# A change to a kernel

A Trainium2 kernel in Tile. Each change is traced through the code before it is run; then its result is given, and at the end why.

## The inputs

From the reference program:

~~~python
kernel_name = 'mk_macaron_d1_jaxref_r4_d3e0fe'
_drawn_inputs = setup_inputs
def setup_inputs(seed: int=0):
    np.random.seed(seed)
    _w = jnp.asarray
    def _L0_attn_setup():
        import jax, jax.numpy as jnp
        import numpy as np
        B_SZ, T, D_IN, H = (8, 256, 256, 256)
        key = jax.random.key(seed)
        ks = jax.random.split(key, 9)
        lim_u = 1.0 / np.sqrt(D_IN)
        return {'x': jax.random.normal(ks[0], (B_SZ, T, D_IN), dtype=jnp.float32), 'W_u': jax.random.uniform(ks[1], (H, D_IN), jnp.float32, -lim_u, lim_u), 'b_u': jax.random.uniform(ks[2], (H,), jnp.float32, -lim_u, lim_u), 'W_g': jax.random.uniform(ks[3], (H, D_IN), jnp.float32, -lim_u, lim_u), 'b_g': jax.random.uniform(ks[4], (H,), jnp.float32, -lim_u, lim_u), 'A': jnp.eye(H, dtype=jnp.float32) * 0.6, 'Bm': jax.random.normal(ks[5], (H, H), dtype=jnp.float32), 'Cm': jax.random.normal(ks[6], (H, H), dtype=jnp.float32), 'D': jax.random.normal(ks[7], (H,), dtype=jnp.float32)}
    _L0_attn_in = _L0_attn_setup()
    def _L0_ffn_setup():
        import math
        import jax, jax.numpy as jnp
        from jax import lax
        import numpy as np
        E = 16
        K = 2
        CF = 1.25
        key = jax.random.key(seed)
        k0, k1, k2, k3, k4 = jax.random.split(key, 5)
        B, S, D, H = (2, 512, 256, 256)
        scale = 0.02
        return {'x': jax.random.normal(k0, (B, S, D), dtype=jnp.float32), 'router_w': jax.random.normal(k1, (D, E), dtype=jnp.float32) * scale, 'gate_w': jax.random.normal(k2, (E, D, H), dtype=jnp.float32) * scale, 'up_w': jax.random.normal(k3, (E, D, H), dtype=jnp.float32) * scale, 'down_w': jax.random.normal(k4, (E, H, D), dtype=jnp.float32) * scale}
    _L0_ffn_in = _L0_ffn_setup()
    _d = {'L0_attn_x': _L0_attn_in['x'], 'L0_attn_W_u': _L0_attn_in['W_u'], 'L0_attn_b_u': _L0_attn_in['b_u'], 'L0_attn_W_g': _L0_attn_in['W_g'], 'L0_attn_b_g': _L0_attn_in['b_g'], 'L0_attn_A': _L0_attn_in['A'], 'L0_attn_Bm': _L0_attn_in['Bm'], 'L0_attn_Cm': _L0_attn_in['Cm'], 'L0_attn_D': _L0_attn_in['D'], 'L0_ffn_router_w': _L0_ffn_in['router_w'], 'L0_ffn_gate_w': _L0_ffn_in['gate_w'], 'L0_ffn_up_w': _L0_ffn_in['up_w'], 'L0_ffn_down_w': _L0_ffn_in['down_w']}
    _x0 = _d['L0_attn_x']
    _d['L0_attn_x'] = jax.random.normal(jax.random.fold_in(jax.random.key(seed), 1), (4, 2048, 256), dtype=_x0.dtype)
    del _x0
    return _d
def setup_inputs(seed=0):
    import zlib
    import numpy as np
    out = dict(_drawn_inputs(seed))
    spreads = {}
    factors = {'L0_attn_b_g': 3.414,
     'L0_attn_D': 3.651,
     'L0_ffn_router_w': 8.0,
     'L0_ffn_gate_w': 8.0,
     'L0_ffn_up_w': 8.0,
     'L0_ffn_down_w': 8.0}
    for name, (base, spread) in spreads.items():
        noise = np.random.default_rng([zlib.crc32(name.encode()), seed]).standard_normal(out[name].shape)
        drawn = base * np.exp(spread * noise) if base else spread * noise
        out[name] = jnp.asarray(drawn.astype(out[name].dtype))
    for name, factor in factors.items():
        out[name] = (out[name] * factor).astype(out[name].dtype)
    return out
~~~

## The kernel

This version passes the check below.

~~~python
from contextlib import ExitStack, nullcontext
import concourse.bass as bass
import concourse.tile as tile
from concourse import mybir
from concourse._compat import with_exitstack
from concourse.masks import make_identity, make_upper_triangular
F32 = mybir.dt.float32
I32 = mybir.dt.int32
AF = mybir.ActivationFunctionType
ALU = mybir.AluOpType
AX = mybir.AxisListType
PSUM = bass.MemoryType.PSUM
DRAM = bass.MemoryType.DRAM
P = 128
D = 256
KC = D // P
E = 16
K = 2
NTOK = 8192
GT = 8
NG = NTOK // (GT * P)
NT = NTOK // P
CAPACITY = 1280
REGION = NTOK + P
NB = (NTOK * K + E * (P - 1)) // P
PER_GROUP = GT * K
EPS = 1e-5
C_TOK, C_EXP, C_W = D, D + 1, D + 3
ROW = D + 8
BATCH = 4
T = NTOK // BATCH
L = 32
NC = T // L
NS = BATCH * NC
SUB = 512
def over_last(ap, n):
    return ap.unsqueeze(len(ap.shape)).to_broadcast([*ap.shape, n])
def over_first(ap, n):
    return ap.unsqueeze(1).to_broadcast([ap.shape[0], n, *ap.shape[1:]])
def window(g):
    first = max(0, PER_GROUP * g - (E - 1))
    return first, (NB if g == NG else PER_GROUP * (g + 1) - (E - 1))
def only_after(tc, group, ins, after):
    for a in after:
        tc.add_manual_dep(
            ins,
            a.name,
            mybir.DependencyInfo(mybir.DependencyClass.Sync, mybir.DependencyReason.DATA),
            reason="rows in common",
        )
    tc.declare_no_dep(ins, group=group, keep=list(after), reason="no rows in common")
    tc.add_to_no_dep_group(group, ins)
@with_exitstack
def macaron_kernel(ctx: ExitStack, tc: tile.TileContext, t: dict, out: bass.AP):
    nc = tc.nc
    const = ctx.enter_context(tc.tile_pool(name="const", bufs=1))
    dram = ctx.enter_context(tc.tile_pool(name="dram", bufs=1, space=DRAM))
    def by_group(rows):
        return rows.rearrange("(g j p) d -> g p j d", j=GT, p=P)
    x_in = by_group(t["x"].flatten_outer_dims())
    mid = dram.tile([NTOK + P, D], F32, name="mid")
    ident = const.tile([P, P], F32, name="ident")
    make_identity(nc, ident)
    before = const.tile([P, P], F32, name="before")
    make_upper_triangular(nc, before, val=1.0, diag=False)
    ones = const.tile([P, P], F32, name="ones")
    nc.vector.memset(ones, 1.0)
    rev = const.tile([P, E], F32, name="rev")
    padio = const.tile([P, E], F32, name="padio")
    blk = const.tile([P, NB + 1], F32, name="blk")
    spare = const.tile([P, 1], I32, name="spare")
    dummy = const.tile([P, 1], I32, name="dummy")
    tri = const.tile([P, E, E], F32, name="tri")
    nc.gpsimd.iota(spare, pattern=[[0, 1]], base=NTOK, channel_multiplier=1)
    nc.gpsimd.iota(dummy, pattern=[[0, 1]], base=E * REGION, channel_multiplier=1)
    tok = const.tile([P, NT], I32, name="tok")
    nc.gpsimd.iota(tok, pattern=[[P, NT]], base=0, channel_multiplier=1)
    with tc.tile_pool(name="count", bufs=1) as cp:
        for dst, step, base, by_p in ((rev, -1, E, 0), (padio, REGION, 0, 1), (blk, 1, 0, 0)):
            i = cp.tile(list(dst.shape), I32, name="i")
            nc.gpsimd.iota(i, pattern=[[step, dst.shape[1]]], base=base, channel_multiplier=by_p)
            nc.vector.tensor_copy(dst, i)
        up = cp.tile([P, E], F32, name="up")
        nc.vector.tensor_scalar(up, rev, -1.0, float(E), ALU.mult, ALU.add)
        nc.vector.tensor_tensor(tri, over_first(up, E), over_last(up, E), ALU.is_le)
    pad = const.tile([P, ROW], F32, name="pad")
    nc.vector.memset(pad, 0.0)
    nc.vector.memset(pad[:, C_EXP : C_EXP + K], -1.0)
    nc.vector.tensor_copy(pad[:, C_TOK : C_TOK + 1].bitcast(I32), spare)
    rw = const.tile([P, KC, E], F32, name="rw")
    nc.scalar.dma_start(rw, t["router_w"].rearrange("(k p) e -> p k e", p=P))
    def load_experts(pool):
        w_gu = pool.tile([P, E, KC, 2, D], F32, name="w_gu")
        w_dn = pool.tile([P, E, KC, D], F32, name="w_dn")
        for e in range(0, E, 4):
            s = slice(e, e + 4)
            for n, w in enumerate(("gate_w", "up_w")):
                nc.scalar.dma_start(
                    w_gu[:, s, :, n, :].rearrange("p e k h -> p (e k) h"),
                    t[w][s].rearrange("e (k p) h -> p (e k) h", p=P),
                )
            nc.scalar.dma_start(
                w_dn[:, s].rearrange("p e k h -> p (e k) h"),
                t["down_w"][s].rearrange("e (k p) h -> p (e k) h", p=P),
            )
        return w_gu, w_dn
    def norm_stats(pool, xt):
        mv = pool.tile([P, GT, 2], F32, name="mv")
        for j in range(GT):
            st = pool.tile([P, nc.vector.BN_STATS_DIM], F32, name="st")
            nc.vector.bn_stats(st, xt[:, j, :])
            nc.vector.bn_aggr(mv[:, j, :], st)
        ve = pool.tile([P, GT], F32, name="ve")
        nc.vector.tensor_scalar_add(ve, mv[:, :, 1], EPS)
        r = pool.tile([P, GT], F32, name="r")
        ri = r.bitcast(I32)
        nc.vector.tensor_single_scalar(ri, ve.bitcast(I32), 1, ALU.logical_shift_right)
        nc.vector.tensor_scalar(ri, ri, -1.0, float(0x5F3759DF), ALU.mult, ALU.add)
        for _ in range(3):
            q = pool.tile([P, GT], F32, name="q")
            nc.vector.scalar_tensor_tensor(q, r, -0.5, r, ALU.mult, ALU.mult)
            nc.vector.tensor_tensor(q, q, ve, ALU.mult)
            rn = pool.tile([P, GT], F32, name="rn")
            nc.vector.scalar_tensor_tensor(rn, q, 1.5, r, ALU.add, ALU.mult)
            r = rn
        return mv, r
    def normalize(dst, src, mv, r, j):
        nc.vector.tensor_scalar(dst, src, mv[:, j, 0:1], r[:, j : j + 1], ALU.subtract, ALU.mult)
    class Half:
        def __init__(self, f, acc):
            self.f, self.acc = f, acc
            self.x_disp = dram.tile([E * REGION + P, ROW], F32, name=f"x_disp{f}")
            self.scatters = [[] for _ in range(NG + 1)]
            self.sums = []
            self.inits = []
            self.stack = ExitStack()
            enter = self.stack.enter_context
            self.sm = enter(tc.tile_pool(name=f"fsm{f}", bufs=2))
            self.xn = enter(tc.tile_pool(name=f"fxn{f}", bufs=2))
            self.xt = enter(tc.tile_pool(name=f"fxt{f}", bufs=3))
            self.one = enter(tc.tile_pool(name=f"fone{f}", bufs=1))
            self.ps_t = enter(tc.tile_pool(name=f"fpt{f}", bufs=3, space=PSUM))
            self.ps_r = enter(tc.tile_pool(name=f"fpr{f}", bufs=1, space=PSUM))
            self.ps = self.xep = self.wp = None
            self.fe = self.one.tile([P, NB + 1], F32, name="fe")
            self.fr = self.one.tile([P, NB + 1], F32, name="fr")
            nc.vector.memset(self.fe, 0.0)
            nc.vector.memset(self.fr, 0.0)
            self.full = self.one.tile([P, E], F32, name="full0")
            nc.vector.memset(self.full, 0.0)
            self.cum = None
            self.n = None
            self.loads, self.products = [], []
            self.nb = 0
            self.scatter(dummy, pad, 0)
        def scatter(self, idx, src, g):
            i = nc.gpsimd.indirect_dma_start(
                out=self.x_disp[:, :],
                out_offset=bass.IndirectOffsetOnAxis(ap=idx, axis=0),
                in_=src,
                in_offset=None,
            ).ins
            only_after(tc, f"rows{self.f}", i, [])
            self.scatters[g].append(i)
        def group(self, g, xt):
            sm = self.sm
            mv, r = norm_stats(sm, xt)
            xn = self.xn.tile([P, GT, ROW], F32, name="xn")
            lg = self.ps_r.tile([P, GT, E], F32, name="lg")
            nc.vector.memset(xn[:, :, C_W + K :], 0.0)
            nc.vector.tensor_copy(
                xn[:, :, C_TOK].bitcast(I32), tok[:, g * GT : (g + 1) * GT]
            )
            for j in range(GT):
                normalize(xn[:, j, 0:D], xt[:, j, :], mv, r, j)
                pt = self.ps_t.tile([P, KC, P], F32, name="pt")
                for k in range(KC):
                    nc.tensor.transpose(pt[:, k, :], xn[:, j, k * P : (k + 1) * P], ident)
                xj = self.xt.tile([P, KC, P], F32, name="xt")
                nc.scalar.copy(xj, pt)
                for k in range(KC):
                    nc.tensor.matmul(
                        lg[:, j, :], lhsT=xj[:, k, :], rhs=rw[:, k, :], start=k == 0, stop=k == KC - 1
                    )
            top = sm.tile([P, GT, K], F32, name="top")
            sel = sm.tile([P, GT, K], F32, name="sel")
            oh = sm.tile([P, GT, K, E], F32, name="oh")
            rest = lg
            for k in range(K):
                nc.vector.tensor_reduce(top[:, :, k], rest, AX.X, ALU.max)
                eq = sm.tile([P, GT, E], F32, name="eq")
                nc.vector.tensor_tensor(eq, rest, over_last(top[:, :, k], E), ALU.is_equal)
                nc.vector.tensor_tensor(eq, eq, over_first(rev, GT), ALU.mult)
                nc.vector.tensor_reduce(sel[:, :, k], eq, AX.X, ALU.max)
                nc.vector.tensor_tensor(
                    oh[:, :, k, :], over_first(rev, GT), over_last(sel[:, :, k], E), ALU.is_equal
                )
                if k < K - 1:
                    rest = sm.tile([P, GT, E], F32, name="rest")
                    nc.vector.scalar_tensor_tensor(
                        rest, oh[:, :, k, :], -1e30, lg, ALU.mult, ALU.add
                    )
            p = sm.tile([P, GT, E], F32, name="p")
            nc.vector.tensor_tensor(p, lg, over_last(top[:, :, 0], E), ALU.subtract)
            nc.scalar.activation(p, p, AF.Exp)
            rs = sm.tile([P, GT], F32, name="rs")
            nc.vector.tensor_reduce(rs, p, AX.X, ALU.add)
            nc.vector.reciprocal(rs, rs)
            pk = sm.tile([P, GT, K], F32, name="pk")
            nc.vector.tensor_tensor(pk, top, over_last(top[:, :, 0], K), ALU.subtract)
            nc.scalar.activation(pk, pk, AF.Exp)
            nc.vector.scalar_tensor_tensor(pk, pk, 0.5, over_last(rs, K), ALU.mult, ALU.mult)
            cum = sm.tile([P, GT + 1, K * E], F32, name="cum")
            if g == 0:
                nc.vector.memset(cum[:, 0, :], 0.0)
            else:
                nc.vector.tensor_copy(cum[:, 0, :], self.cum[:, GT, :])
            ohf = oh.rearrange("p j k e -> p j (k e)")
            for j in range(GT):
                nc.vector.tensor_tensor(cum[:, j + 1, :], cum[:, j, :], ohf[:, j, :], ALU.add)
            self.cum = cum
            pr = self.ps_r.tile([P, GT, K, E], F32, name="pr")
            prf = pr.rearrange("p j k e -> p (j k e)")
            nc.tensor.matmul(
                prf, lhsT=before, rhs=ohf.rearrange("p j s -> p (j s)"), start=True, stop=False
            )
            nc.tensor.matmul(
                prf,
                lhsT=ones,
                rhs=cum[:, 0:GT, :].rearrange("p j s -> p (j s)"),
                start=False,
                stop=True,
            )
            rk = sm.tile([P, GT, K, E], F32, name="rk")
            nc.scalar.copy(rk, pr)
            both = sm.tile([P, GT, E], F32, name="both")
            nc.vector.tensor_tensor(both, rk[:, :, 0, :], rk[:, :, 1, :], ALU.add)
            m = sm.tile([P, GT, K, E], F32, name="m")
            for k in range(K):
                nc.vector.tensor_tensor(m[:, :, k, :], oh[:, :, k, :], both, ALU.mult)
            pos = sm.tile([P, GT, K], F32, name="pos")
            nc.vector.tensor_reduce(pos, m, AX.X, ALU.add)
            nc.vector.tensor_tensor(rk, rk, oh, ALU.mult)
            mine = sm.tile([P, GT, K], F32, name="mine")
            nc.vector.tensor_reduce(mine, rk, AX.X, ALU.add)
            nc.vector.scalar_tensor_tensor(
                xn[:, :, C_W : C_W + K], mine, float(CAPACITY), pk, ALU.is_lt, ALU.mult
            )
            nc.vector.tensor_scalar(
                xn[:, :, C_EXP : C_EXP + K], sel, -1.0, float(E), ALU.mult, ALU.add
            )
            rowf = sm.tile([P, GT, K], F32, name="rowf")
            nc.vector.scalar_tensor_tensor(rowf, sel, -float(REGION), pos, ALU.mult, ALU.add)
            row = sm.tile([P, GT, K], I32, name="row")
            nc.vector.tensor_scalar_add(row, rowf, float(E * REGION))
            for j in range(GT):
                for k in range(K):
                    self.scatter(row[:, j, k : k + 1], xn[:, j, :], g)
            tot = self.ps_r.tile([P, K * E], F32, name="pr")
            nc.tensor.matmul(tot, lhsT=ones, rhs=cum[:, GT, :], start=True, stop=True)
            cnt = sm.tile([P, K, E], F32, name="cnt")
            nc.scalar.copy(cnt.rearrange("p k e -> p (k e)"), tot)
            n = sm.tile([P, E], F32, name="n")
            nc.vector.tensor_tensor(n, cnt[:, 0, :], cnt[:, 1, :], ALU.add)
            self.n = n
            ni = sm.tile([P, E], I32, name="ni")
            nc.vector.tensor_copy(ni, n)
            nc.vector.tensor_single_scalar(ni, ni, 7, ALU.logical_shift_right)
            full = sm.tile([P, E], F32, name="full")
            nc.vector.tensor_copy(full, ni)
            new = sm.tile([P, E], F32, name="new")
            nc.vector.tensor_tensor(new, full, self.full, ALU.subtract)
            self.list_blocks(g, self.full, new)
            self.full = full
        def list_blocks(self, g, old, new):
            sm = self.sm
            lo = max(0, PER_GROUP * g - (E - 1))
            hi = min(PER_GROUP * (g + 1), NB + 1) if g < NG else NB + 1
            w = hi - lo
            bs = blk[:, lo:hi]
            base = sm.tile([P, 1], F32, name="base")
            nc.vector.tensor_reduce(base, old, AX.X, ALU.add)
            tr = sm.tile([P, E, E], F32, name="tr")
            nc.vector.tensor_tensor(tr, tri, over_first(new, E), ALU.mult)
            end = sm.tile([P, E], F32, name="end")
            nc.vector.tensor_reduce(end, tr, AX.X, ALU.add)
            nc.vector.tensor_scalar(end, end, base[:, 0:1], None, ALU.add)
            q = sm.tile([P, E], F32, name="qb")
            nc.vector.tensor_tensor(q, old, new, ALU.add)
            nc.vector.tensor_tensor(q, q, end, ALU.subtract)
            dq = sm.tile([P, E], F32, name="dq")
            nc.vector.memset(dq[:, E - 1 : E], 0.0)
            nc.vector.tensor_tensor(dq[:, : E - 1], q[:, 1:], q[:, : E - 1], ALU.subtract)
            le = sm.tile([P, w, E], F32, name="le")
            nc.vector.tensor_tensor(le, over_first(end, w), over_last(bs, E), ALU.is_le)
            eb = sm.tile([P, w], F32, name="eb")
            nc.vector.tensor_reduce(eb, le, AX.X, ALU.add)
            nc.vector.tensor_tensor(le, le, over_first(dq, w), ALU.mult)
            mb = sm.tile([P, w], F32, name="mb")
            nc.vector.tensor_reduce(mb, le, AX.X, ALU.add)
            nc.vector.scalar_tensor_tensor(mb, mb, q[:, 0:1], bs, ALU.add, ALU.add)
            row = sm.tile([P, w], F32, name="rowb")
            nc.vector.tensor_scalar_mul(row, eb, float(REGION))
            nc.vector.scalar_tensor_tensor(row, mb, float(P), row, ALU.mult, ALU.add)
            ok = sm.tile([P, w], F32, name="ok")
            nc.vector.tensor_scalar(ok, bs, base[:, 0:1], None, ALU.is_ge)
            nc.vector.scalar_tensor_tensor(
                ok, eb, float(E) - 0.5, ok, ALU.is_lt, ALU.mult
            )
            for dst, src in ((self.fe, eb), (self.fr, row)):
                nc.vector.tensor_tensor(src, src, ok, ALU.mult)
                nc.vector.tensor_tensor(dst[:, lo:hi], dst[:, lo:hi], src, ALU.add)
            if g == NG:
                none = sm.tile([P, w], F32, name="none")
                nc.vector.tensor_scalar(
                    none, bs, end[:, E - 1 : E], float(E * REGION), ALU.is_ge, ALU.mult
                )
                nc.vector.tensor_tensor(
                    self.fr[:, lo:hi], self.fr[:, lo:hi], none, ALU.add
                )
        def end_groups(self):
            sm = self.sm
            padr = sm.tile([P, E], I32, name="padr")
            nc.vector.tensor_tensor(padr, self.n, padio, ALU.add)
            for e in range(E):
                self.scatter(padr[:, e : e + 1], pad, NG)
            new = sm.tile([P, E], F32, name="new")
            nc.vector.scalar_tensor_tensor(
                new, self.full, -float(P), self.n, ALU.mult, ALU.add
            )
            nc.vector.tensor_single_scalar(new, new, 0.5, ALU.is_ge)
            self.list_blocks(NG, self.full, new)
        def open_experts(self, w_gu, w_dn):
            enter = self.stack.enter_context
            f = self.f
            self.w_gu, self.w_dn = w_gu, w_dn
            self.xep = enter(tc.tile_pool(name=f"exe{f}", bufs=6))
            self.wp = enter(tc.tile_pool(name=f"ew{f}", bufs=3))
            self.maps = enter(tc.tile_pool(name=f"em{f}", bufs=2))
            self.ps = enter(tc.tile_pool(name=f"ep{f}", bufs=2, space=PSUM))
            self.ps_o = enter(tc.tile_pool(name=f"eo{f}", bufs=1, space=PSUM))
        def blocks(self, g):
            lo, hi = window(g)
            n = hi - lo
            emap = self.maps.tile([1, n], I32, name="emap")
            rmap = self.maps.tile([1, n], I32, name="rmap")
            eb = self.maps.tile([P, n], F32, name="ebs")
            nc.vector.tensor_copy(emap, self.fe[0:1, lo:hi])
            nc.vector.tensor_copy(rmap, self.fr[0:1, lo:hi])
            nc.vector.tensor_copy(eb, self.fe[:, lo:hi])
            loads, products, wp, ps = self.loads, self.products, self.wp, self.ps
            for b in range(n):
                with tc.issue_after(loads[-4]) if len(loads) >= 4 else nullcontext():
                    row = nc.sync.value_load(rmap[0:1, b : b + 1], min_val=0, max_val=E * REGION)
                with tc.issue_after(products[-2]) if len(products) >= 2 else nullcontext():
                    e = nc.tensor.value_load(emap[0:1, b : b + 1], min_val=0, max_val=E - 1)
                xe = self.xep.tile([P, ROW], F32, name="xe")
                load = nc.sync.dma_start(xe, self.x_disp[bass.ds(row, P), :]).ins
                only_after(tc, f"rows{self.f}", load, sum(self.scatters[: g + 1], []))
                loads.append(load)
                pt = self.ps_t.tile([P, KC, P], F32, name="pt")
                for k in range(KC):
                    nc.tensor.transpose(pt[:, k, :], xe[:, k * P : (k + 1) * P], ident)
                xt = wp.tile([P, KC, P], F32, name="xt")
                nc.scalar.copy(xt, pt)
                wk = wp.tile([P, K], F32, name="wk")
                w = wp.tile([P, 1], F32, name="w")
                nc.vector.scalar_tensor_tensor(
                    wk,
                    xe[:, C_EXP : C_EXP + K],
                    eb[:, b : b + 1],
                    xe[:, C_W : C_W + K],
                    ALU.is_equal,
                    ALU.mult,
                )
                nc.vector.tensor_tensor(w, wk[:, 0:1], wk[:, 1:2], ALU.add)
                gu = ps.tile([P, 2, D], F32, name="gu")
                for k in range(KC):
                    nc.tensor.matmul(
                        gu.rearrange("p n h -> p (n h)"),
                        lhsT=xt[:, k, :],
                        rhs=self.w_gu[:, bass.ds(e, 1), k].rearrange("p a n h -> p (a n h)"),
                        start=k == 0,
                        stop=k == KC - 1,
                    )
                h = wp.tile([P, D], F32, name="h")
                nc.scalar.activation(h, gu[:, 0, :], AF.Silu)
                nc.vector.tensor_tensor(h, h, gu[:, 1, :], ALU.mult)
                pht = self.ps_t.tile([P, KC, P], F32, name="pt")
                for k in range(KC):
                    nc.tensor.transpose(pht[:, k, :], h[:, k * P : (k + 1) * P], ident)
                ht = wp.tile([P, KC, P], F32, name="ht")
                nc.vector.tensor_copy(ht, pht)
                po = self.ps_o.tile([P, D], F32, name="po")
                for k in range(KC):
                    last = nc.tensor.matmul(
                        po,
                        lhsT=ht[:, k, :],
                        rhs=self.w_dn[:, bass.ds(e, 1), k].rearrange("p a d -> p (a d)"),
                        start=k == 0,
                        stop=k == KC - 1,
                    )
                products.append(last.ins)
                ye = wp.tile([P, D], F32, name="ye")
                nc.scalar.mul(ye, po, w[:, 0:1])
                add = nc.gpsimd.indirect_dma_start(
                    out=self.acc[:, :],
                    out_offset=bass.IndirectOffsetOnAxis(
                        ap=xe[:, C_TOK : C_TOK + 1].bitcast(I32), axis=0
                    ),
                    in_=ye,
                    in_offset=None,
                    compute_op=ALU.add,
                ).ins
                new = self.inits[: g + 1] if b == 0 else []
                only_after(tc, f"sums{self.f}", add, self.sums[-1:] + new)
                self.sums.append(add)
        def start_sums(self, g, xt):
            i = nc.sync.dma_start(by_group(self.acc[0:NTOK, :])[g], xt).ins
            only_after(tc, f"sums{self.f}", i, [])
            self.inits.append(i)
        def close(self):
            self.stack.close()
    with tc.tile_pool(name="weights1", bufs=1, side="right") as wpool:
        w_gu, w_dn = load_experts(wpool)
        half1 = Half(1, mid)
        half1.open_experts(w_gu, w_dn)
        xp = half1.stack.enter_context(tc.tile_pool(name="xp", bufs=3))
        for g in range(NG):
            xt = xp.tile([P, GT, D], F32, name="x")
            nc.sync.dma_start(xt, x_in[g])
            half1.start_sums(g, xt)
            half1.group(g, xt)
            if g == NG - 1:
                half1.end_groups()
            if g:
                half1.blocks(g - 1)
        half1.blocks(NG - 1)
        half1.blocks(NG)
        half1.close()
    right = ExitStack()
    xpool = right.enter_context(tc.tile_pool(name="x", bufs=1, side="right"))
    xg = {}
    spool = right.enter_context(tc.tile_pool(name="states", bufs=1, side="right"))
    s_all = spool.tile([P, KC, NTOK], F32, name="s_all")
    def at_step(h, i):
        return s_all[:, h, :].rearrange("p (n i) -> p i n", i=L)[:, i, :]
    awp = right.enter_context(tc.tile_pool(name="aw", bufs=1, side="right"))
    def load_square(name, pool=awp):
        w = pool.tile([P, KC, D], F32, name=name)
        nc.scalar.dma_start(w, t[name].rearrange("(k p) d -> p k d", p=P))
        return w
    cm_t = load_square("Cm_t")
    d_b = awp.tile([P, D], F32, name="d_b")
    nc.scalar.dma_start(d_b, t["D"].partition_broadcast(P))
    with ExitStack() as scan:
        sw = scan.enter_context(tc.tile_pool(name="sw", bufs=1))
        wu_t, wg_t, bm_t = (load_square(n, sw) for n in ("Wu_t", "Wg_t", "Bm_t"))
        bias = {}
        for n in ("b_u", "b_g"):
            bias[n] = sw.tile([P, KC], F32, name=n)
            nc.scalar.dma_start(bias[n], t[n])
        pow_t = {}
        a_t = pow_t[1] = load_square("A_t", sw)
        with ExitStack() as ustack:
            enter = ustack.enter_context
            sm = enter(tc.tile_pool(name="usm", bufs=2))
            xnp = enter(tc.tile_pool(name="uxn", bufs=3))
            big = enter(tc.tile_pool(name="ubig", bufs=1))
            sgp = enter(tc.tile_pool(name="usg", bufs=2))
            pwp = enter(tc.tile_pool(name="upw", bufs=2))
            ps_t = enter(tc.tile_pool(name="upt", bufs=2, space=PSUM))
            ps_u = enter(tc.tile_pool(name="upu", bufs=4, space=PSUM))
            ps_p = enter(tc.tile_pool(name="upp", bufs=2, space=PSUM))
            def times(lhsT, rhs, h, pool, name):
                ps = pool.tile([P, rhs.shape[-1]], F32, name=name)
                for k in range(KC):
                    nc.tensor.matmul(
                        ps,
                        lhsT=lhsT[:, k, h * P : (h + 1) * P],
                        rhs=rhs[:, k, :],
                        start=k == 0,
                        stop=k == KC - 1,
                    )
                return ps
            for g in range(NG):
                xg[g] = xpool.tile([P, GT, D], F32, name=f"x{g}")
                nc.sync.dma_start(xg[g], by_group(mid[0:NTOK, :])[g])
                mv, r = norm_stats(sm, xg[g])
                xt = big.tile([P, KC, GT * P], F32, name="xt")
                for j in range(GT):
                    xn = xnp.tile([P, D], F32, name="xn")
                    normalize(xn, xg[g][:, j, :], mv, r, j)
                    pt = ps_t.tile([P, KC, P], F32, name="pt")
                    for k in range(KC):
                        nc.tensor.transpose(pt[:, k, :], xn[:, k * P : (k + 1) * P], ident)
                    nc.scalar.copy(xt[:, :, j * P : (j + 1) * P], pt)
                subs = [slice(s, s + SUB) for s in range(0, GT * P, SUB)]
                u = big.tile([P, KC, GT * P], F32, name="u")
                for s in subs:
                    for h in range(KC):
                        ps = times(wu_t, xt[:, :, s], h, ps_u, "ps")
                        nc.scalar.activation(u[:, h, s], ps, AF.Gelu, bias=bias["b_u"][:, h : h + 1])
                for s in subs:
                    for h in range(KC):
                        ps = times(wg_t, xt[:, :, s], h, ps_u, "ps")
                        sg = sgp.tile([P, SUB], F32, name="sg")
                        nc.scalar.activation(sg, ps, AF.Sigmoid, bias=bias["b_g"][:, h : h + 1])
                        nc.vector.tensor_tensor(u[:, h, s], u[:, h, s], sg, ALU.mult)
                for s in subs:
                    t0 = g * GT * P + s.start
                    for h in range(KC):
                        ps = times(bm_t, u[:, :, s], h, ps_u, "ps")
                        nc.vector.tensor_copy(s_all[:, h, t0 : t0 + SUB], ps)
            m = load_square("A", pwp)
            mt = a_t
            power = 1
            while power < T // 2:
                power *= 2
                sq = pwp.tile([P, KC, D], F32, name="sq") if power < T // 2 else None
                sq_t = (sw if power >= L else pwp).tile(
                    [P, KC, D], F32, name=f"pow{power}" if power >= L else "sq_t"
                )
                for h in range(KC):
                    nc.scalar.copy(sq_t[:, h, :], times(m, mt, h, ps_p, "pp"))
                    if sq is not None:
                        nc.scalar.copy(sq[:, h, :], times(mt, m, h, ps_p, "pp"))
                m, mt = sq, sq_t
                pow_t[power] = sq_t
        fp = scan.enter_context(tc.tile_pool(name="sf", bufs=2))
        gp = scan.enter_context(tc.tile_pool(name="sg", bufs=1))
        pss = scan.enter_context(tc.tile_pool(name="sps", bufs=2, space=PSUM))
        def step(lhsT, rhs, n):
            ps = [pss.tile([P, NS], F32, name=f"ps{h}") for h in range(KC)]
            for k in range(KC):
                for h in range(KC):
                    nc.tensor.matmul(
                        ps[h][:, :n],
                        lhsT=lhsT[:, k, h * P : (h + 1) * P],
                        rhs=rhs[k],
                        start=k == 0,
                        stop=k == KC - 1,
                    )
            return ps
        carry = [gp.tile([P, BATCH, NC + 1], F32, name=f"carry{h}") for h in range(KC)]
        for h in range(KC):
            nc.vector.memset(carry[h][:, :, 0:1], 0.0)
        f = [at_step(h, 0) for h in range(KC)]
        for i in range(1, L):
            ps = step(a_t, f, NS)
            nf = []
            for h in range(KC):
                if i < L - 1:
                    dst = fp.tile([P, NS], F32, name=f"f{h}")
                    nc.vector.tensor_tensor(dst, ps[h], at_step(h, i), ALU.add)
                    nf.append(dst)
                else:
                    nc.vector.tensor_tensor(
                        carry[h][:, :, 1:],
                        ps[h].rearrange("p (b c) -> p b c", b=BATCH),
                        at_step(h, i).rearrange("p (b c) -> p b c", b=BATCH),
                        ALU.add,
                    )
            f = nf
        s = 1
        while s < NC:
            n = NC - s
            ps = step(pow_t[L * s], [c[:, :, 1 : 1 + n] for c in carry], BATCH * n)
            for h in range(KC):
                dst = carry[h][:, :, 1 + s :]
                nc.vector.tensor_tensor(
                    dst, ps[h][:, : BATCH * n].rearrange("p (b c) -> p b c", b=BATCH), dst, ALU.add
                )
            s *= 2
        f = [c[:, :, 0:NC] for c in carry]
        for i in range(L):
            ps = step(a_t, f, NS)
            f = []
            for h in range(KC):
                dst = fp.tile([P, NS], F32, name=f"f{h}")
                nc.vector.tensor_tensor(dst, ps[h], at_step(h, i), ALU.add)
                nc.scalar.copy(at_step(h, i), dst)
                f.append(dst)
    half2 = Half(2, out)
    with tc.tile_pool(name="yt", bufs=3) as ytp, tc.tile_pool(
        name="yps", bufs=3, space=PSUM
    ) as yps:
        for g in range(NG):
            for j in range(GT):
                t0 = (g * GT + j) * P
                py = yps.tile([P, D], F32, name="py")
                for k in range(KC):
                    nc.tensor.matmul(
                        py,
                        lhsT=s_all[:, k, t0 : t0 + P],
                        rhs=cm_t[:, k, :],
                        start=k == 0,
                        stop=k == KC - 1,
                    )
                yt = ytp.tile([P, D], F32, name="yt")
                nc.vector.tensor_tensor(yt, py, d_b, ALU.add)
                nc.vector.tensor_tensor(xg[g][:, j, :], xg[g][:, j, :], yt, ALU.add)
            half2.start_sums(g, xg[g])
            half2.group(g, xg[g])
    half2.end_groups()
    right.close()
    with tc.tile_pool(name="weights2", bufs=1, side="right") as wpool:
        w_gu, w_dn = load_experts(wpool)
        half2.open_experts(w_gu, w_dn)
        for g in range(NG + 1):
            half2.blocks(g)
        half2.close()
def kernel(
    L0_attn_x,
    L0_attn_W_u,
    L0_attn_b_u,
    L0_attn_W_g,
    L0_attn_b_g,
    L0_attn_A,
    L0_attn_Bm,
    L0_attn_Cm,
    L0_attn_D,
    L0_ffn_router_w,
    L0_ffn_gate_w,
    L0_ffn_up_w,
    L0_ffn_down_w,
):
    import numpy as np
    import concourse.bacc as bacc
    from concourse.bass_utils import run_bass_kernel_spmd
    def turned(w):
        return np.ascontiguousarray(np.asarray(w).T)
    def by_partition(b):
        return turned(np.asarray(b).reshape(KC, P))
    arrays = {
        "x": np.asarray(L0_attn_x),
        "Wu_t": turned(L0_attn_W_u),
        "Wg_t": turned(L0_attn_W_g),
        "b_u": by_partition(L0_attn_b_u),
        "b_g": by_partition(L0_attn_b_g),
        "A": np.asarray(L0_attn_A),
        "A_t": turned(L0_attn_A),
        "Bm_t": turned(L0_attn_Bm),
        "Cm_t": turned(L0_attn_Cm),
        "D": np.asarray(L0_attn_D),
        "router_w": np.asarray(L0_ffn_router_w),
        "gate_w": np.asarray(L0_ffn_gate_w),
        "up_w": np.asarray(L0_ffn_up_w),
        "down_w": np.asarray(L0_ffn_down_w),
    }
    arrays = {f"in_{n}_dram": np.ascontiguousarray(a) for n, a in arrays.items()}
    nc = bacc.Bacc("TRN2", target_bir_lowering=False, num_devices=1)
    aps = {
        n[3:-5]: nc.dram_tensor(n, a.shape, mybir.dt.from_np(a.dtype), kind="ExternalInput").ap()
        for n, a in arrays.items()
    }
    out = nc.dram_tensor("out_dram", (NTOK + P, D), F32, kind="ExternalOutput").ap()
    with tile.TileContext(nc) as tc:
        macaron_kernel(tc, aps, out)
    r = run_bass_kernel_spmd(nc, [arrays], core_ids=[0])
    return r.results[0]["out_dram"][:NTOK].reshape(BATCH, T, D)
~~~

## The check

Each version is built for the chip and then run in the instruction-level simulator with its race detector on. The run must end, and the outputs must be finite and agree with the reference within bounds. A version can fail by a data race, a semaphore race, a deadlock, NaN or inf, wrong values, a read of memory that it has not written, or a refusal by the build. The simulator fills memory that was never written with NaN and refuses most reads of bytes that still belong to an earlier tile. Tile gives a tile its slot at its first write; tiles of one tag take their slots in the order in which the code first writes them, while other ready work may be reordered; a deadlock over slots is found when the kernel is built. The race detector takes semaphore waits and drains, with what follows from them, as order. Queue order serves between TensorE's matmuls and transposes, except in the row-tile case below; on another engine it does not order a compute instruction's write after an earlier compute instruction's read, whatever the distance. It also counts as data races, when nothing orders them, two engines on one PSUM bank and 32-partition quadrant, reads included; two matmuls from different row tiles of one tiling mode into one bank and quadrant; and two Pool instructions in which different Q7 cores both read or both write the same 16 partitions, the cores being counted from each operand's start partition. A wait on an engine's compute instruction covers its earlier compute instructions. Most reads of SBUF or PSUM bytes last written under another tensor's name are refused, padding included.

## Change 1, to the kernel above

~~~diff
--- before.py
+++ after.py
@@ -58,7 +58,7 @@
     def by_group(rows):
         return rows.rearrange("(g j p) d -> g p j d", j=GT, p=P)
     x_in = by_group(t["x"].flatten_outer_dims())
-    mid = dram.tile([NTOK + P, D], F32, name="mid")
+    out_v = by_group(out.flatten_outer_dims())
     ident = const.tile([P, P], F32, name="ident")
     make_identity(nc, ident)
     before = const.tile([P, P], F32, name="before")
@@ -68,15 +68,19 @@
     rev = const.tile([P, E], F32, name="rev")
     padio = const.tile([P, E], F32, name="padio")
     blk = const.tile([P, NB + 1], F32, name="blk")
-    spare = const.tile([P, 1], I32, name="spare")
+    spare = const.tile([P, 1], F32, name="spare")
     dummy = const.tile([P, 1], I32, name="dummy")
     tri = const.tile([P, E, E], F32, name="tri")
-    nc.gpsimd.iota(spare, pattern=[[0, 1]], base=NTOK, channel_multiplier=1)
     nc.gpsimd.iota(dummy, pattern=[[0, 1]], base=E * REGION, channel_multiplier=1)
-    tok = const.tile([P, NT], I32, name="tok")
-    nc.gpsimd.iota(tok, pattern=[[P, NT]], base=0, channel_multiplier=1)
+    tok = const.tile([P, NT], F32, name="tok")
     with tc.tile_pool(name="count", bufs=1) as cp:
-        for dst, step, base, by_p in ((rev, -1, E, 0), (padio, REGION, 0, 1), (blk, 1, 0, 0)):
+        for dst, step, base, by_p in (
+            (rev, -1, E, 0),
+            (padio, REGION, 0, 1),
+            (blk, 1, 0, 0),
+            (spare, 0, K * NTOK, 1),
+            (tok, K * P, 0, K),
+        ):
             i = cp.tile(list(dst.shape), I32, name="i")
             nc.gpsimd.iota(i, pattern=[[step, dst.shape[1]]], base=base, channel_multiplier=by_p)
             nc.vector.tensor_copy(dst, i)
@@ -86,7 +90,7 @@
     pad = const.tile([P, ROW], F32, name="pad")
     nc.vector.memset(pad, 0.0)
     nc.vector.memset(pad[:, C_EXP : C_EXP + K], -1.0)
-    nc.vector.tensor_copy(pad[:, C_TOK : C_TOK + 1].bitcast(I32), spare)
+    nc.vector.tensor_copy(pad[:, C_TOK : C_TOK + 1], spare)
     rw = const.tile([P, KC, E], F32, name="rw")
     nc.scalar.dma_start(rw, t["router_w"].rearrange("(k p) e -> p k e", p=P))
     def load_experts(pool):
@@ -127,18 +131,18 @@
     def normalize(dst, src, mv, r, j):
         nc.vector.tensor_scalar(dst, src, mv[:, j, 0:1], r[:, j : j + 1], ALU.subtract, ALU.mult)
     class Half:
-        def __init__(self, f, acc):
-            self.f, self.acc = f, acc
+        def __init__(self, f):
+            self.f = f
             self.x_disp = dram.tile([E * REGION + P, ROW], F32, name=f"x_disp{f}")
+            self.puts = []
             self.scatters = [[] for _ in range(NG + 1)]
-            self.sums = []
-            self.inits = []
-            self.stack = ExitStack()
-            enter = self.stack.enter_context
+            self.y_disp = dram.tile([K * NTOK + P, D], F32, name=f"y_disp{f}")
+            self.whole, self.front, self.back = ExitStack(), ExitStack(), ExitStack()
+            self.one = self.whole.enter_context(tc.tile_pool(name=f"fone{f}", bufs=1))
+            enter = self.front.enter_context
             self.sm = enter(tc.tile_pool(name=f"fsm{f}", bufs=2))
             self.xn = enter(tc.tile_pool(name=f"fxn{f}", bufs=2))
             self.xt = enter(tc.tile_pool(name=f"fxt{f}", bufs=3))
-            self.one = enter(tc.tile_pool(name=f"fone{f}", bufs=1))
             self.ps_t = enter(tc.tile_pool(name=f"fpt{f}", bufs=3, space=PSUM))
             self.ps_r = enter(tc.tile_pool(name=f"fpr{f}", bufs=1, space=PSUM))
             self.ps = self.xep = self.wp = None
@@ -168,9 +172,7 @@
             xn = self.xn.tile([P, GT, ROW], F32, name="xn")
             lg = self.ps_r.tile([P, GT, E], F32, name="lg")
             nc.vector.memset(xn[:, :, C_W + K :], 0.0)
-            nc.vector.tensor_copy(
-                xn[:, :, C_TOK].bitcast(I32), tok[:, g * GT : (g + 1) * GT]
-            )
+            nc.vector.tensor_copy(xn[:, :, C_TOK], tok[:, g * GT : (g + 1) * GT])
             for j in range(GT):
                 normalize(xn[:, j, 0:D], xt[:, j, :], mv, r, j)
                 pt = self.ps_t.tile([P, KC, P], F32, name="pt")
@@ -330,15 +332,19 @@
             )
             nc.vector.tensor_single_scalar(new, new, 0.5, ALU.is_ge)
             self.list_blocks(NG, self.full, new)
-        def open_experts(self, w_gu, w_dn):
-            enter = self.stack.enter_context
+        def open_experts(self, w_gu, w_dn, ps_t=None):
+            enter = self.back.enter_context
             f = self.f
             self.w_gu, self.w_dn = w_gu, w_dn
             self.xep = enter(tc.tile_pool(name=f"exe{f}", bufs=6))
             self.wp = enter(tc.tile_pool(name=f"ew{f}", bufs=3))
             self.maps = enter(tc.tile_pool(name=f"em{f}", bufs=2))
             self.ps = enter(tc.tile_pool(name=f"ep{f}", bufs=2, space=PSUM))
-            self.ps_o = enter(tc.tile_pool(name=f"eo{f}", bufs=1, space=PSUM))
+            if ps_t is None:
+                self.ps_t = enter(tc.tile_pool(name=f"et{f}", bufs=3, space=PSUM))
+            self.ps_o = enter(
+                tc.tile_pool(name=f"eo{f}", bufs=1 if ps_t else 2, space=PSUM)
+            )
         def blocks(self, g):
             lo, hi = window(g)
             n = hi - lo
@@ -348,6 +354,7 @@
             nc.vector.tensor_copy(emap, self.fe[0:1, lo:hi])
             nc.vector.tensor_copy(rmap, self.fr[0:1, lo:hi])
             nc.vector.tensor_copy(eb, self.fe[:, lo:hi])
+            f = self.f
             loads, products, wp, ps = self.loads, self.products, self.wp, self.ps
             for b in range(n):
                 with tc.issue_after(loads[-4]) if len(loads) >= 4 else nullcontext():
@@ -372,8 +379,17 @@
                     xe[:, C_W : C_W + K],
                     ALU.is_equal,
                     ALU.mult,
-                )
-                nc.vector.tensor_tensor(w, wk[:, 0:1], wk[:, 1:2], ALU.add)
+                    accum_out=w,
+                )
+                to = wp.tile([P, 1], I32, name="to")
+                nc.vector.scalar_tensor_tensor(
+                    to,
+                    xe[:, C_EXP + 1 : C_EXP + 2],
+                    eb[:, b : b + 1],
+                    xe[:, C_TOK : C_TOK + 1],
+                    ALU.is_equal,
+                    ALU.add,
+                )
                 gu = ps.tile([P, 2, D], F32, name="gu")
                 for k in range(KC):
                     nc.tensor.matmul(
@@ -403,33 +419,32 @@
                 products.append(last.ins)
                 ye = wp.tile([P, D], F32, name="ye")
                 nc.scalar.mul(ye, po, w[:, 0:1])
-                add = nc.gpsimd.indirect_dma_start(
-                    out=self.acc[:, :],
-                    out_offset=bass.IndirectOffsetOnAxis(
-                        ap=xe[:, C_TOK : C_TOK + 1].bitcast(I32), axis=0
-                    ),
+                put = nc.gpsimd.indirect_dma_start(
+                    out=self.y_disp[:, :],
+                    out_offset=bass.IndirectOffsetOnAxis(ap=to, axis=0),
                     in_=ye,
                     in_offset=None,
-                    compute_op=ALU.add,
                 ).ins
-                new = self.inits[: g + 1] if b == 0 else []
-                only_after(tc, f"sums{self.f}", add, self.sums[-1:] + new)
-                self.sums.append(add)
-        def start_sums(self, g, xt):
-            i = nc.sync.dma_start(by_group(self.acc[0:NTOK, :])[g], xt).ins
-            only_after(tc, f"sums{self.f}", i, [])
-            self.inits.append(i)
-        def close(self):
-            self.stack.close()
+                only_after(tc, f"outputs{f}", put, [])
+                self.puts.append(put)
+        def combine(self, pool, g, xt):
+            yv = self.y_disp[0 : K * NTOK, :].rearrange("(g j p k) d -> g p j k d", j=GT, p=P, k=K)
+            n = GT // 2
+            for i in range(0, GT, n):
+                y = pool.tile([P, n, K, D], F32, name="y")
+                load = nc.sync.dma_start(y, yv[g, :, i : i + n]).ins
+                only_after(tc, f"outputs{self.f}", load, self.puts)
+                for k in range(K):
+                    xs = xt[:, i : i + n, :]
+                    nc.vector.tensor_tensor(xs, xs, y[:, :, k, :], ALU.add)
     with tc.tile_pool(name="weights1", bufs=1, side="right") as wpool:
         w_gu, w_dn = load_experts(wpool)
-        half1 = Half(1, mid)
-        half1.open_experts(w_gu, w_dn)
-        xp = half1.stack.enter_context(tc.tile_pool(name="xp", bufs=3))
+        half1 = Half(1)
+        half1.open_experts(w_gu, w_dn, half1.ps_t)
+        xp = half1.back.enter_context(tc.tile_pool(name="xp", bufs=3))
         for g in range(NG):
             xt = xp.tile([P, GT, D], F32, name="x")
             nc.sync.dma_start(xt, x_in[g])
-            half1.start_sums(g, xt)
             half1.group(g, xt)
             if g == NG - 1:
                 half1.end_groups()
@@ -437,10 +452,12 @@
                 half1.blocks(g - 1)
         half1.blocks(NG - 1)
         half1.blocks(NG)
-        half1.close()
+        half1.back.close()
+        half1.front.close()
+        half1.whole.close()
+    xpool = ctx.enter_context(tc.tile_pool(name="x", bufs=1))
+    xg = {}
     right = ExitStack()
-    xpool = right.enter_context(tc.tile_pool(name="x", bufs=1, side="right"))
-    xg = {}
     spool = right.enter_context(tc.tile_pool(name="states", bufs=1, side="right"))
     s_all = spool.tile([P, KC, NTOK], F32, name="s_all")
     def at_step(h, i):
@@ -465,6 +482,7 @@
         with ExitStack() as ustack:
             enter = ustack.enter_context
             sm = enter(tc.tile_pool(name="usm", bufs=2))
+            yp = enter(tc.tile_pool(name="uy", bufs=2))
             xnp = enter(tc.tile_pool(name="uxn", bufs=3))
             big = enter(tc.tile_pool(name="ubig", bufs=1))
             sgp = enter(tc.tile_pool(name="usg", bufs=2))
@@ -485,7 +503,8 @@
                 return ps
             for g in range(NG):
                 xg[g] = xpool.tile([P, GT, D], F32, name=f"x{g}")
-                nc.sync.dma_start(xg[g], by_group(mid[0:NTOK, :])[g])
+                nc.sync.dma_start(xg[g], x_in[g])
+                half1.combine(yp, g, xg[g])
                 mv, r = norm_stats(sm, xg[g])
                 xt = big.tile([P, KC, GT * P], F32, name="xt")
                 for j in range(GT):
@@ -581,7 +600,7 @@
                 nc.vector.tensor_tensor(dst, ps[h], at_step(h, i), ALU.add)
                 nc.scalar.copy(at_step(h, i), dst)
                 f.append(dst)
-    half2 = Half(2, out)
+    half2 = Half(2)
     with tc.tile_pool(name="yt", bufs=3) as ytp, tc.tile_pool(
         name="yps", bufs=3, space=PSUM
     ) as yps:
@@ -600,16 +619,21 @@
                 yt = ytp.tile([P, D], F32, name="yt")
                 nc.vector.tensor_tensor(yt, py, d_b, ALU.add)
                 nc.vector.tensor_tensor(xg[g][:, j, :], xg[g][:, j, :], yt, ALU.add)
-            half2.start_sums(g, xg[g])
             half2.group(g, xg[g])
     half2.end_groups()
+    half2.front.close()
     right.close()
     with tc.tile_pool(name="weights2", bufs=1, side="right") as wpool:
         w_gu, w_dn = load_experts(wpool)
         half2.open_experts(w_gu, w_dn)
         for g in range(NG + 1):
             half2.blocks(g)
-        half2.close()
+        half2.back.close()
+        half2.whole.close()
+    with tc.tile_pool(name="yo", bufs=4) as yop:
+        for g in range(NG):
+            half2.combine(yop, g, xg[g])
+            nc.scalar.dma_start(out_v[g], xg[g])
 def kernel(
     L0_attn_x,
     L0_attn_W_u,
@@ -654,8 +678,8 @@
         n[3:-5]: nc.dram_tensor(n, a.shape, mybir.dt.from_np(a.dtype), kind="ExternalInput").ap()
         for n, a in arrays.items()
     }
-    out = nc.dram_tensor("out_dram", (NTOK + P, D), F32, kind="ExternalOutput").ap()
+    out = nc.dram_tensor("out_dram", (BATCH, T, D), F32, kind="ExternalOutput").ap()
     with tile.TileContext(nc) as tc:
         macaron_kernel(tc, aps, out)
     r = run_bass_kernel_spmd(nc, [arrays], core_ids=[0])
-    return r.results[0]["out_dram"][:NTOK].reshape(BATCH, T, D)
+    return r.results[0]["out_dram"]
~~~

### Trace

1. The hunks in order.
 - `mid` goes and `out_v` comes. `spare` and `tok` become F32, filled through the `count` loop with (0, K*NTOK, 1) and (K*P, 0, K). `pad` and `xn` column `C_TOK` lose their bitcasts.
 - `Half` loses `acc`, `sums` and `inits`. It gains `y_disp` [16512, 256], `puts`, and three stacks, `whole`, `front` and `back`.
 - `open_experts` takes an optional `ps_t`; without one it opens `et{f}` with 3 banks and `eo` with 2.
 - `blocks` forms `w` by `accum_out` and a new I32 tile `to`. The accumulating chained DMA becomes a plain scatter into `y_disp` with no ordering.
 - `combine` loads `y_disp` rows after all puts and adds them to `xg`. It runs in `ustack` from pool `uy` and at the end from pool `yo`.
 - `xpool` moves to the left under `ctx`. The output is written from `xg` by the scalar queue, with shape (4, 2048, 256).

2. Constants. `tok[p, n]` = 256n + 2p, twice the token number; the last is 256·63 + 254 = 16382. `spare[p]` = 16384 + p. All are exact in fp32. Tag `i` has one slot sized by `blk` (144 elements), so 64 columns fit, and each reuse follows the preceding `tensor_copy`. `pad` copies `spare` after the loop. Closed.

3. Row contents. Columns are 0..255, `C_TOK` 256, experts 257..258, weights 259..260, and the memset covers 261..263. Every column of `xn` is written before its scatter, under the tensor that the scatter reads. Closed.

4. Is `to` right? It is (second expert == block expert) + `C_TOK`. Token 0 gives 0 for its first expert and 1 for its second. Token 8191 gives 16382 and 16383. The experts differ because `rest` masks the first by -1e30. Pads hold -1 while `eb` is 0..15, so a pad gives 16384 + p, at most 16511 of 16512 rows. Conversion to I32 is exact. Closed for bounds and values.

5. Is `w` right? `wk` has two elements, at most one nonzero, and the old line added them. `accum_out=w` gives the same number if the accumulator adds; the ops of that output are not printed. Operands are F32 SBUF tiles starting at partition 0, so no quadrant mismatch arises. The Vector page describes the accumulator output as a second instruction, and Tile tracks `w` to the ACT reader.

6. Are all `y_disp` rows read by `combine` written? Each (token, k) is scattered into its expert's region even beyond `CAPACITY`, where only its weight is zero. Full blocks are listed once as counts grow, and partial ones at `NG`. `window` covers blocks 0 to 142. Hence rows 0..16383 each get one put, and `combine` carries edges from every entry of `self.puts`. The view index (g j p k) equals 2·token + k. Closed.

7. Pools. Half1 enters whole, front, back and closes in reverse. For half2, front closes after `end_groups`, before back is entered; `fe` and `fr` live in `one` under `whole`, so `blocks` still has them. PSUM in half1: 3 + 2 + 2 + 1 = 8. Half2 groups: 3 + 2 + 3 = 8. Half2 experts: 2 + 3 + 2 = 7. Closed.

8. SBUF is tightest in `ustack`. Bytes per partition:
 - const: 4768.
 - `x` 65536, `s_all` 65536, `aw` 3072.
 - `sw`: 6144 + 64 + 2048 + 6·2048 = 20544.
 - `usm` 448, `uy` 2·8192 = 16384, `uxn` 3072, `ubig` 16384, `usg` 4096, `upw` 12288.
 The total is 212128 against about 212,800 (about 208 KiB, the usable figure on the Trainium skill's SBUF page). About 700 bytes remain, so it fits on the printed allocations. The last phase has 96 KiB of weights, 64 KiB of `x` and modest pools; `yo` adds 32 KiB only after the weights close.

9. Slots and waiting. `uy` has two slots for loads that wait on puts. Those puts need only half1's resources, already ahead in program order. The loads of `x_in[g]` go to distinct `x{g}` tiles. No cycle appears. `xg[g]` receives both adds before the scalar DMA, and Tile tracks that.

10. Are the puts free of common rows, as `only_after(tc, f"outputs{f}", put, [])` states? Real tokens: yes, by step 4. Pad rows: `end_groups` scatters `pad` row p to position n_e + p of each expert. A partial block with r real rows thus holds pad rows 0..127 - r, whose `to` values start at 16384. Two partial blocks, say experts 0 and 1 with r = 60 and r = 100, write rows 16384..16451 and 16384..16411. Rows 16384..16411 are common. The 16 partial blocks are consecutive in the final windows. Blocks past the end use row E*REGION, where all 128 rows are `pad`, and each writes all of 16384..16511.

11. What orders two such puts? The old chain `self.sums[-1:]` is gone, and `declare_no_dep` with an empty keep list removes the `y_disp` dependency. `ye` and `to` come from `wp` with three slots, so block b+3 waits for put b. Blocks b, b+1 and b+2 have different slots and no wait on each other's put. `issue_after(products[-2])` and `issue_after(loads[-4])` tie TensorE and SP to earlier instructions of their own queues, not to a put. Both puts issue from Pool, but the Trainium skill's DMA page says that DMAs on one engine or queue are not ordered and that only the completion semaphore orders them. Adjacent puts b and b+1 are therefore unordered writes to common DRAM rows.

12. Harm to values: every pad output is 0 and rows from 16384 up are never read by `combine`, so the result would stay right. The accesses still overlap. The earlier x_disp scatters differ: their pad destinations lie in separate expert regions, with `dummy` in its own rows.

13. Weighing. Values, bounds, pool order and space close, space by about 700 bytes. The fault left is the write-write overlap on the spare rows of `y_disp`, present on every schedule with two adjacent partial or empty blocks, first in half1's closing windows. Whether the detector resolves indirect destinations row by row, or orders writes of one queue, is not printed; that leaves real room for a pass. On the printed rules the forecast is a data race in DRAM.

Verdict before the run: it fails with a data race (chance of passing: 45 in 100).

### Result

The version failed with a data race.

~~~text
RaceCondition: Single-core race (core 0)
WRITE(y_disp1_126) without proper synchronization with prior op WRITE(y_disp1_126) that updates DMASW6_49 to 576, but this WRITE only waited on DMASW6_49 >= 560. Both are SDMA packets (numbered per (queue, engine) ring, over the whole run, in the order their producers registered them): prior is packet #286 on SWDGE queue 0 (qPoolDynamic) engine 0; current is packet #287 on SWDGE queue 0 (qPoolDynamic) engine 0: same ring (engine 0), but no packet from #286 up to (not including) #287 carries DMB or WB, and a bit on the later packet itself orders nothing before it. Remedy: DMB or WB on the earli [cut]
Prior Instruction I-9341 :  PL DMACopy wait:S[Activation_49]>=520 out=[dt.float32@y_disp1_126_set:[[256, 16512], [1, 256]]] in=[dt.float32@ye_9337_set:[[256, 128], [1, 256]], dt.int32@to_9321_set:[[1, 128], [1, 1]], R[Pool_last_index_9339]] queue=qPoolDynamic mode=Copy oob_is_err=True cce_op=AluOpType.bypass single_packet=False ant_dge_precooked=False  update:S[DMASW6_49]+=16
Current Instruction I-9390 :  PL DMACopy wait:S[Activation_49]>=523 out=[dt.float32@y_disp1_126_set:[[256, 16512], [1, 256]]] in=[dt.float32@ye_9386_set:[[256, 128], [1, 256]], dt.int32@to_9370_set:[[1, 128], [1, 1]], R[Pool_last_index_9388]] queue=qPoolDynamic mode=Copy oob_is_err=True cce_op=AluOpType.bypass single_packet=False ant_dge_precooked=False  update:S[DMASW7_49]+=16
~~~

## Trying a fix

Steps 10 and 11 found this: I-9341 and I-9390 are adjacent puts writing `y_disp1_126` on one ring, packets #286 and #287, and the second waited only for `DMASW6_49 >= 560`, not 576. Padding occurs only from block 113, so chaining the `NG` window suffices; the remedy text is cut.

~~~diff
--- before.py
+++ after.py
@@ -426,5 +426,5 @@
                     in_offset=None,
                 ).ins
-                only_after(tc, f"outputs{f}", put, [])
+                only_after(tc, f"outputs{f}", put, self.puts[-1:] if g == NG else [])
                 self.puts.append(put)
         def combine(self, pool, g, xt):
~~~

At least 113 blocks are full, and `window(NG)` is 113 to 142, so every block with padding now waits for the put before it. Puts of earlier windows have distinct token rows and stay free. Each added edge points backwards to a put whose inputs come earlier, so no cycle arises, and no space is added. The remaining risk is a hidden fault in half 2, in `combine`, or in what `accum_out` adds. Chance of passing: 86 in 100.

The patched version passed the check.

The run confirms that chaining the window `g == NG` removes the race reported on `y_disp1`, and that half 2, which uses the same `blocks`, passes too; it does not test the chip, where the patched version was not run. The patch cures the fault but adds more order than needed: it also gives up the overlap among full blocks that fall in 113 to 142, whose token rows are distinct. Earlier windows keep their unordered puts. Another mend would be to give each block of this window its own spare rows in `y_disp`, so that no two puts share a row and no order is needed.

## Why change 1 failed

The deciding rule is that being on one ring does not order two DMAs that write common bytes, while a completion wait does, as the DMA page of the Trainium skill says. Before the change, the chain `self.sums[-1:]` supplied that wait.

On a chip only the checker objects: pad weights are 0, both writes carry zeros, and `combine` reads only `self.y_disp[0 : K * NTOK, :]` (chip not run).

The trace in hindsight. The forecast was right. Steps 10 and 11 decided it. One claim in step 10 is imprecise: "The 16 partial blocks are consecutive in the final windows". There are at most 16, since an expert whose count is a multiple of 128 has none, and in each half all lie in one window, 113..142. The example ranges recount correctly, as do 212128 bytes and the bank sums. The two runs settle step 13's doubts: writes on one ring are not taken as ordered, and, since the patched version passes with the puts of the earlier windows still unchained, destinations are compared by the rows they name. Step 11's reading of `declare_no_dep` with an empty keep list was an inference, now borne out. Step 5 left the accumulator's ops open; the patched version passes with `accum_out=w`, so the sum it forms is right within the bounds.

To carry over. When an ordered chain of accumulating scatters becomes plain scatters declared independent, compute the targets of padding and empty blocks too: two writes to a shared spare row race unless something, such as a completion wait, orders them, even if nothing reads the row.
